# A change to a kernel

A Trainium2 kernel in raw Bass. Each change is traced through the code before it is run; then its result is given, and at the end why.

## The inputs

The reference program's inputs, by name, type and shape:

~~~text
L0_attn_hidden_states: float32 [2, 1024, 512]
L0_attn_Wq: float32 [384, 512]
L0_attn_Wk: float32 [384, 512]
L0_attn_Wv: float32 [384, 512]
L0_attn_Wo: float32 [512, 384]
L0_attn_Wb: float32 [6, 512]
L0_attn_Wa: float32 [6, 512]
L0_attn_Wg: float32 [384, 512]
L0_attn_conv_q: float32 [384, 4]
L0_attn_conv_k: float32 [384, 4]
L0_attn_conv_v: float32 [384, 4]
L0_attn_o_norm_w: float32 [64]
L0_attn_A_log: float32 [6]
L0_attn_dt_bias: float32 [6]
L0_ffn_gate_W_packed: int32 [4096, 256]
L0_ffn_gate_scales: float32 [4096, 16]
L0_ffn_up_W_packed: int32 [4096, 256]
L0_ffn_up_scales: float32 [4096, 16]
L0_ffn_down_W_packed: int32 [512, 2048]
L0_ffn_down_scales: float32 [512, 128]
L1_attn_wq_d: float32 [512, 64]
L1_attn_wkv_d: float32 [512, 64]
L1_attn_wq_u: float32 [64, 256]
L1_attn_wk_u: float32 [64, 256]
L1_attn_wv_u: float32 [64, 512]
L1_attn_wo: float32 [512, 512]
L1_ffn_w_gate: float32 [512, 2048]
L1_ffn_w_up: float32 [512, 2048]
L1_ffn_w_down: float32 [2048, 512]
~~~

## The kernel

This version passes the check below. Parts that the changes do not touch are left out, as marked.

~~~python
from contextlib import ExitStack
import numpy as np
import concourse.bass as bass
from concourse import mybir
F32 = mybir.dt.float32
F32R = mybir.dt.float32r
F16 = mybir.dt.float16
BF16 = mybir.dt.bfloat16
I32 = mybir.dt.int32
ALU = mybir.AluOpType
ACT = mybir.ActivationFunctionType
AX = mybir.AxisListType
P = 128
BATCH, SEQ, DIM = 2, 1024, 512
TOKENS = BATCH * SEQ
TILES = TOKENS // P
KT = DIM // P
TB = 512
# ... lines 19 to 22 left out
    def __init__(self, nc, prefix, give_back=False):
        self.nc, self.prefix, self.stack = nc, prefix, ExitStack()
# ... lines 25 to 33 left out
    def sb(self, name, shape, dt=F32):
        return self.stack.enter_context(self.nc.sbuf_tensor(f"{self.prefix}_{name}", shape, dt))
    def ps(self, name, shape, dt=F32):
        return self.stack.enter_context(self.nc.psum_tensor(f"{self.prefix}_{name}", shape, dt))
    def sem(self, name):
        self.sems.append(self.nc.alloc_semaphore(name=f"{self.prefix}_{name}"))
        return self.sems[-1]
# ... lines 41 to 50 left out
def normalise(nc, prefix, stream, ident, feat_hi, feat_lo, feature_tiles, arrivals=None,
              prefetch=None):
    with Scope(nc, prefix) as s:
# ... lines 54 to 57 left out
        BUFFERS = 4
        normed = s.sb("normed", [P, BUFFERS, DIM])
        turned = [s.ps(f"turned{b}", [P, KT, P]) for b in range(BUFFERS)]
# ... lines 61 to 63 left out
        hi_done, lo_done = s.sem("hi_done"), s.sem("lo_done")
# ... lines 65 to 100 left out
            def low(i, b):
                dve.wait_ge(hi_done, i + 1)
                cols = bass.ts(i, P)
                dve.tensor_tensor(feat_lo[:, :, cols], turned[b][:], feat_hi[:, :, cols].bitcast(F32),
                                  ALU.subtract).then_inc(lo_done, 1)
# ... lines 106 to 142 left out
    words, scale, loaded = staging
    sp.dma_start(words[:], codes[bass.ds(group, 1), :, :].rearrange("g p c -> (g p) c")).then_inc(loaded, 16)
    src = scales[bass.ds(group, 1), :, :]
    rows = bass.AP(tensor=src.tensor, offset=src.offset,
                   ap=[[FP4_COLS, P // 16], [0, 16], [1, FP4_COLS]])
    sp.dma_start(scale[:], rows).then_inc(loaded, 16)
def nvfp4_feed_forward(nc, stream, feat_hi, feat_lo, codes, scales, staging):
    words, scale, loaded = staging
# ... lines 151 to 317 left out
KEY = HEADS0 * HEAD_DIM0
CT = KEY // P
CHUNK = P
CHUNKS = SEQ // CHUNK
# ... lines 322 to 332 left out
def project_conv(nc, feat_hi, feat_lo, w_qkv, conv_w, qkv, prefetch):
    with Scope(nc, "pc") as s:
# ... lines 335 to 339 left out
        rows = [s.sb(f"rows{q}", [P, BATCH, SEQ]) for q in range(3)]
# ... lines 341 to 369 left out
        def _(act):
# ... lines 371 to 379 left out
            def body(tile, first, last):
                for q in range(3):
# ... lines 382 to 385 left out
                    for blk in range(BLOCKS):
                        act.wait_ge(product_done, 4 * n + blk + 13)
                        b, half = divmod(blk, SEQ // TB)
# ... lines 389 to 399 left out
        def _(dve):
# ... lines 401 to 407 left out
            def body(tile, last):
                for q in range(3):
# ... lines 410 to 414 left out
                    row = rows[q][:]
                    for i in range(CONV):
                        at = 3 * CONV * tile + CONV * q + i
                        tap = taps[:, bass.ds(at, 1)]
                        src = padded[:, q, :, i:i + SEQ]
# ... lines 420 to 444 left out
def gates_and_decays(nc, feat_hi, feat_lo, w32, rows, arrived, gate, beta, decay):
    with Scope(nc, "gd") as s:
# ... lines 447 to 490 left out
        def _(dve):
# ... lines 492 to 499 left out
            def weight(i):
                dve.wait_ge(silu_done, i + 1)
                row = gate[:, bass.ds(i, 1), 0:KEY]
# ... lines 503 to 528 left out
            spread = rate[:].rearrange("p (o h) -> p o h", o=1).broadcast_to([P, TILES, HEADS0])
# ... lines 530 to 532 left out
def delta_rule(nc, stream, ident, mask, hidden, qkv, beta, decay, w_out):
    with Scope(nc, "dr", give_back=True) as s:
# ... lines 535 to 574 left out
        turned, sums_done, dlog_done, fm_turned, kk_done, qk_done, t0_turned = (
            s.sem(x) for x in ("turned", "sums_done", "dlog_done", "fm_turned", "kk_done", "qk_done", "t0_turned"))
        y_ps, z_ps, w_ps, u_ps, o_ps, state_ps, o_turned, out_ps = (
# ... lines 578 to 581 left out
        summed, normed, scaled, small, a_done, att_done, tt_done, y_done, t_done = (
# ... lines 583 to 610 left out
        def _(sp):
            sp.dma_start(w32, w_out.rearrange("(k p) n -> p k n", p=P)).then_inc(arrived, 16)
            def load(c):
                for b in range(BATCH):
                    cols = slice(b * SEQ + c * CHUNK, b * SEQ + (c + 1) * CHUNK)
                    sp.dma_start(raw[c % 2][:, b], qkv[:, :, cols].rearrange("i p t -> p i t")).then_inc(raw_in[c % 2], 16)
            load(0)
            for c in range(CHUNKS):
# ... lines 619 to 622 left out
                for b in range(BATCH):
                    sp.wait_ge(gated, 2 * c + b + 1)
                    rows = hidden[(b * CHUNKS + c) * P:(b * CHUNKS + c + 1) * P, :]
# ... lines 626 to 713 left out
        def _(dve):
# ... lines 715 to 733 left out
            def add_output(c):
                dve.wait_ge(residual_in, 32 * c + 32)
                for b in range(BATCH):
                    dve.wait_ge(out_ps, 2 * c + b + 1)
                    row = stream[:, tile_of(b, c), :]
                    bank = banks[6 + b][:].rearrange("p (o n) -> p o n", o=1)
                    dve.tensor_tensor(row, row, bank, ALU.add).then_inc(written, 1)
            def chunk(c, first):
# ... lines 742 to 790 left out
                for b in range(BATCH):
                    dve.wait_ge(u_ps, 2 * c + b + 1)
                    own = slice(HEADS0 * b, HEADS0 * (b + 1))
# ... lines 794 to 818 left out
                for b in range(BATCH):
                    row = o_n[:, b:b + 1, :]
# ... lines 821 to 827 left out
        def _(pe):
# ... lines 829 to 843 left out
            def chunk(c, pair, u, first):
# ... lines 845 to 878 left out
                for kind, done in ((0, kk_done), (1, qk_done)):
                    pe.wait_ge(fm_done, 6 * c + 6)
                    for i in (0, 1, 2, 3, 4, 5, 6, 7, 8, 10, 9, 11):
# ... lines 882 to 888 left out
                        if i in (6, 7, 11):
                            last.then_inc(done, 1)
# ... lines 891 to 971 left out
def delta_attention(nc, stream, ident, mask, arrivals, hidden, w_qkv, conv_w, w_gate, head_rows, w_out):
    with Scope(nc, "da") as keep:
        qkv = nc.dram_tensor("qkv", (3 * CT, P, TOKENS), F32).ap()
        beta, decay = keep.sb("beta", [P, TILES, HEADS0]), keep.sb("decay", [P, TILES, HEADS0])
        with Scope(nc, "daf") as f:
# ... lines 977 to 983 left out
            project_conv(nc, feat_hi, feat_lo, w_qkv, conv_w, qkv, gate_loads)
            gates_and_decays(nc, feat_hi, feat_lo, gate_w, gate_rows, gate_in, stream, beta, decay)
        delta_rule(nc, stream, ident, mask, hidden, qkv, beta, decay, w_out)
HEADS1, HALF, HEAD_DIM1, LATENT = 16, 16, 32, 64
# ... lines 988 to 994 stand in the diff
        wd32 = s.sb("wd32", [P, KT, P])
        wv32 = s.sb("wv32", [P, DIM])
        wd_hi, wd_lo = s.sb("wd_hi", [P, KT, P], F32R), s.sb("wd_lo", [P, KT, P], F32R)
        wv_hi, wv_lo = s.sb("wv_hi", [P, DIM], F32R), s.sb("wv_lo", [P, DIM], F32R)
        lat_ps = [s.ps(f"lat{b}", [P, TB]) for b in range(2)]
        val_ps = [s.ps(f"val{b}", [P, DIM]) for b in range(2)]
        arrived = s.sem("arrived")
# ... lines 1002 to 1013 stand in the diff
            sp.dma_start(wv32[KV, :], w_value).then_inc(arrived, 16)
        @block.scalar
        def _(act):
            act.wait_ge(arrived, 32)
            act.copy(wd_hi[:], wd32[:]).then_inc(w_hi_done, 1)
            act.copy(wv_hi[KV, :], wv32[KV, :]).then_inc(w_hi_done, 1)
            for b in range(BLOCKS):
                act.wait_ge(lat_done, b + 1)
# ... lines 1022 to 1029 stand in the diff
            dve.tensor_tensor(wd_lo[:], wd32[:], wd_hi[:].bitcast(F32), ALU.subtract).then_inc(w_lo_done, 1)
            dve.tensor_tensor(wv_lo[KV, :], wv32[KV, :], wv_hi[KV, :].bitcast(F32),
                              ALU.subtract).then_inc(w_lo_done, 1)
            for b in range(BLOCKS):
                dve.wait_ge(hi_done, b + 1)
# ... lines 1035 to 1044 stand in the diff
            pe.wait_ge(w_lo_done, 2)
            for b in range(BLOCKS):
                if b >= 2:
                    pe.wait_ge(lo_done, b - 1)
                cols = slice(b * TB, (b + 1) * TB)
                for kt in range(KT):
                    last = matmul3(pe, lat_ps[b % 2][:], wd_hi[:, kt, :], wd_lo[:, kt, :],
                                   feat_hi[:, kt, cols], feat_lo[:, kt, cols], kt == 0, kt == KT - 1)
                last.then_inc(lat_done, 1)
            for i in range(TILES):
# ... lines 1055 to 1065 stand in the diff
        tables = s.sb("tables", [P, 2, SEQ])
        part = s.sb("part", [P, 4, SEQ])
        rot = s.sb("rot", [P, 2, SEQ])
        rot_hi, rot_lo = s.sb("rot_hi", [P, 2, SEQ], F32R), s.sb("rot_lo", [P, 2, SEQ], F32R)
        product = [s.ps(f"product{b}", [P, 2, TB]) for b in range(4)]
        arrived, wu_hi_done, wu_lo_done = s.sem("arrived"), s.sem("wu_hi_done"), s.sem("wu_lo_done")
# ... lines 1072 to 1078 stand in the diff
                body(n, n // QUADS, n % QUADS)
        @block.sync
# ... lines 1081 to 1094 stand in the diff
        def _(pe):
            pe.sem_inc(proj_done, 4)
            pe.wait_ge(wu_lo_done, 1)
            def body(n, b, quad):
# ... lines 1099 to 1108 left out
        def _(dve):
            dve.wait_ge(wu_hi_done, 1)
            dve.tensor_tensor(wu_lo[:], wu32[:], wu_hi[:].bitcast(F32), ALU.subtract).then_inc(wu_lo_done, 1)
            dve.sem_inc(part_done, 4)
            def low(n):
                dve.wait_ge(rot_hi_done, n + 1)
                dve.tensor_tensor(rot_lo[:, n % 2, :], rot[:, n % 2, :], rot_hi[:, n % 2, :].bitcast(F32),
                                  ALU.subtract).then_inc(rot_lo_done, 1)
# ... lines 1117 to 1128 left out
        def _(pool):
            def body(n, b, quad):
                pool.wait_ge(part_done, 2 * n + 6)
                pool.wait_ge(stored[quad % 2], 32 * (QUADS // 2 * b + quad // 2) + 32)
                pool.tensor_tensor(rot[:, quad % 2, :], part[:, 2 * (n % 2), :], part[:, 2 * (n % 2) + 1, :], ALU.add).then_inc(rot_done, 1)
            passes(pool, body)
        @block.scalar
        def _(act):
            act.wait_ge(arrived, 32)
            act.copy(wu_hi[:], wu32[:]).then_inc(wu_hi_done, 1)
            def body(n, b, quad):
# ... lines 1140 to 1179 stand in the diff
                body(n, False, False)
# ... lines 1181 to 1356 stand in the diff
                scores = k_scores if prologue and t % 2 else q_scores
                if not prologue:
                    pe.wait_ge(max_done, T * g + t)
                elif T * g + t >= 2:
                    pe.wait_ge(max_done, T * g + t - 1)
                for half in range(2):
                    last = pe.matmul(scores[:, half, :], q_stack[j][:, t * P:(t + 1) * P],
                                     k_stack[j][:, half * TB:(half + 1) * TB], start=True, stop=True)
                last.then_inc(a_done, 1)
# ... lines 1366 to 1376 stand in the diff
                    last = pe.matmul(k_scores[:, half, :], k_stack[j][:, t * P:(t + 1) * P],
                                     q_stack[j][:, half * TB:(half + 1) * TB], start=True, stop=True)
                last.then_inc(b_done, 1)
# ... lines 1380 to 1407 stand in the diff
                    g = QUAD * n + j
                    early = first and j == 0
                    for t in range(T):
                        ahead, tile = divmod(t + AHEAD, T)
                        if t == 5 and not early:
                            if not (last and j == QUAD - 1):
                                pe.wait_ge(top_copied, g + 2)
# ... lines 1415 to 1425 left out
            turn_top(0, 0, True)
            for t in range(AHEAD - T):
                query_scores(1, 0, 1, t, True)
            pe.wait_ge(max_done, AHEAD)
# ... lines 1430 to 1438 stand in the diff
        w_hi, w_lo = s.sb("w_hi", [P, kts, DIM], F32R), s.sb("w_lo", [P, kts, DIM], F32R)
        source = s.sb("source", [P, 2, width])
# ... lines 1441 to 1447 stand in the diff
        block = s.block()
# ... lines 1449 to 1455 stand in the diff
                with pool.Fori(0, QTILES // 2) as pair:
                    for b in range(2):
                        tile = 2 * pair + b
                        pool.wait_ge(turned_done, QTILES * sequence + tile + 1)
                        src = mixed[:, bass.ts(sequence, QUADS), bass.ds(tile, 1), :].rearrange("p q o d -> p (q o) d")
                        pool.tensor_copy(source[:, b, :].rearrange("p (q d) -> p q d", q=QUADS), src)\
                            .then_inc(source_done, 1)
        @block.scalar
        def _(act):
            act.wait_ge(arrived, 16)
            act.copy(w_hi[:], w32[:]).then_inc(w_hi_done, 1)
            with act.Fori(0, TILES // 4) as i:
                for b in range(4):
                    act.wait_ge(turned_done, 4 * i + b + 3)
                    act.wait_ge(out_done, 4 * i + b + 1)
                    act.copy(x_hi[:, b], turned[b][:]).then_inc(hi_done, 1)
        @block.vector
        def _(dve):
            dve.wait_ge(w_hi_done, 1)
            dve.tensor_tensor(w_lo[:], w32[:], w_hi[:].bitcast(F32), ALU.subtract).then_inc(w_lo_done, 1)
            dve.sem_inc(lo_done, 4)
            dve.sem_inc(added, 2)
            def low(i, b):
                dve.wait_ge(hi_done, i + 1)
                dve.tensor_tensor(x_lo[:, b], turned[b][:], x_hi[:, b].bitcast(F32),
                                  ALU.subtract).then_inc(lo_done, 1)
            def add(i, b):
                dve.wait_ge(out_done, i + 5)
                tile = stream[:, bass.ds(i, 1), :]
                dve.tensor_tensor(tile, tile, out_ps[b % 2][:], ALU.add).then_inc(added, 1)
            def body(i, last):
                for pair in range(2):
                    for b in (2 * pair, 2 * pair + 1):
                        if not (last and pair):
                            low(4 * i + b + 2, (b + 2) % 4)
                    for b in (2 * pair, 2 * pair + 1):
# ... lines 1492 to 1498 stand in the diff
        @block.tensor
        def _(pe):
            pe.sem_inc(turned_done, 2)
            pe.sem_inc(out_done, 4)
            pe.wait_ge(w_lo_done, 1)
            def turn(i, b):
                pe.wait_ge(source_done, i + 1)
                pe.wait_ge(lo_done, i + 1)
# ... lines 1507 to 1509 left out
            def product(i, b):
                pe.wait_ge(lo_done, i + 5)
# ... lines 1512 to 1515 left out
                last.then_inc(out_done, 1)
# ... lines 1517 to 1522 left out
                        product(4 * i + b, b)
            for b in range(2):
                turn(b, b)
            with pe.Fori(0, TILES // 4 - 1) as i:
# ... lines 1527 to 1547 stand in the diff
def load_sparse(sp, staged, arrived, weights, group, part):
    sp.dma_start(staged[part % 2][:], weights[group, part]).then_inc(arrived[part], 16)
def sparse_feed_forward(nc, stream, feat_hi, feat_lo, weights, staged, arrived, out):
    with Scope(nc, "sp") as s:
        WIDE = 4 * DIM
# ... lines 1553 to 1572 left out
        def _(sp):
            def load(group, part):
                load_sparse(sp, staged, arrived, weights, group, part)
# ... lines 1576 to 1584 left out
            for tb in range(BLOCKS):
                sp.wait_ge(added, SUB * (BLOCKS * (SPARSE_GROUPS - 1) + tb + 2))
                rows = out[tb * TB:(tb + 1) * TB, :].rearrange("(i p) d -> p i d", p=P)
                sp.dma_start(rows, stream[:, tb * SUB:(tb + 1) * SUB, :]).then_inc(stored, 16)
            sp.wait_ge(stored, 16 * BLOCKS)
        @block.vector
        def _(dve):
# ... lines 1592 to 1594 left out
            def low_weights(g, part):
                dve.wait_ge(w_hi_done, 3 * g + part + 1)
                dve.tensor_tensor(w_lo[part][:], staged[part % 2][:], w_hi[part][:].bitcast(F32),
                                  ALU.subtract).then_inc(w_lo_done, 1)
            def add(n, tb):
                for j in range(SUB):
                    dve.wait_ge(down_done, SUB * (n + 1) + j + 1)
                    tile = stream[:, tb * SUB + j, :]
                    dve.tensor_tensor(tile, tile, down_ps[j][:], ALU.add).then_inc(added, 1)
            def body(g, first, last):
                for tb in range(BLOCKS):
# ... lines 1606 to 1616 left out
                    for a, at in ((0, 0), (1, 3), (2, 5)):
                        count = 3 - a
# ... lines 1619 to 1638 left out
                    dve.tensor_tensor(h_lo[:], hidden[:], h_hi[:].bitcast(F32), ALU.subtract).then_inc(h_lo_done, 1)
# ... lines 1640 to 1680 left out
        def _(pe):
# ... lines 1682 to 1697 left out
            def down(n, g, tb):
# ... lines 1699 to 1701 left out
                for j in range(SUB):
                    pe.wait_ge(added, SUB * n + j + 1)
                    rows = slice(j * P, (j + 1) * P)
# ... lines 1705 to 1720 left out
def four_sublayers(nc, hidden, ident_in, masks_in, w_qkv, conv_w, w_gate, head_rows, w_out0, codes, scales,
                   w_down1, w_value1, w_up1, cos_sin, w_out1, w_sparse, out):
    with Scope(nc, "k") as s:
        stream = s.sb("stream", [P, TILES, DIM])
        ident = s.sb("ident", [P, P])
        arrived = [s.sem(f"arrived{q}") for q in range(BLOCKS)]
        constants_in = s.sem("constants_in")
        with Scope(nc, "l0") as l0:
            mask = l0.sb("mask", [P, N_MASKS, P])
            with nc.Block() as block:
                @block.sync
                def _(sp):
                    for q in range(BLOCKS):
                        rows = hidden[q * TB:(q + 1) * TB, :].rearrange("(i p) d -> p i d", p=P)
# ... lines 1735 to 1755 left out
def rotary_tables():
    inverse = (1.0 / 10000.0 ** (np.arange(0, HALF, 2, dtype=np.float32) / HALF)).astype(np.float32)
# ... lines 1758 to 1773 left out
def nvfp4_layout(x):
    def rows(a):
# ... lines 1776 to 1787 left out
        at = slice(side * LATENT, (side + 1) * LATENT)
        for which, cols in enumerate((w, w[..., swapped])):
# ... lines 1790 to 1820 left out
~~~

## The check

Each version is built for the chip and then run in the instruction-level simulator with its race detector on. The run must end, and the outputs must be finite and agree with the reference within bounds. A version can fail by a data race, a semaphore race, a deadlock, NaN or inf, wrong values, a read of memory that it has not written, or a refusal by the build. The simulator fills memory that was never written with NaN and refuses most reads of bytes that still belong to an earlier tile.

## Change 1, to the kernel above

~~~diff
--- before.py
+++ after.py
@@ -988,7 +988,6 @@
 QUAD = 4
 QUADS = HEADS1 // QUAD
 QTILES = SEQ // P
-PARKED = 4 * SEQ // DIM
 STACK = 4 * HALF
 def latents(nc, feat_hi, feat_lo, w_down, w_value, lat_hi, lat_lo, values):
     with Scope(nc, "lat") as s:
@@ -1002,12 +1001,12 @@
         w_hi_done, w_lo_done = s.sem("w_hi_done"), s.sem("w_lo_done")
         lat_done, val_done = s.sem("lat_done"), s.sem("val_done")
         hi_done, lo_done = s.sem("hi_done"), s.sem("lo_done")
-        val_hi_done, val_lo_done = s.sem("val_hi_done"), s.sem("val_lo_done")
+        val_copied = s.sem("val_copied")
         block = s.block()
         KV = slice(LATENT, 2 * LATENT)
-        def values_of(i, half):
+        def values_of(i):
             b, tile = divmod(i, QTILES)
-            return values[:, QUADS * b:QUADS * (b + 1), tile, :, half * HEAD_DIM1:(half + 1) * HEAD_DIM1]
+            return values[:, QUADS * b:QUADS * (b + 1), tile, :, :]
         @block.sync
         def _(sp):
             sp.dma_start(wd32[:], w_down.rearrange("(k p) n -> p k n", p=P)).then_inc(arrived, 16)
@@ -1022,8 +1021,8 @@
                 act.copy(lat_hi[:, b * TB:(b + 1) * TB], lat_ps[b % 2][:]).then_inc(hi_done, 1)
             for i in range(TILES):
                 act.wait_ge(val_done, i + 1)
-                act.copy(values_of(i, 0), val_ps[i % 2][:].rearrange("p (q h d) -> p q h d", q=QUADS, h=QUAD))\
-                   .then_inc(val_hi_done, 1)
+                act.copy(values_of(i), val_ps[i % 2][:].rearrange("p (q h d) -> p q h d", q=QUADS, h=QUAD))\
+                   .then_inc(val_copied, 1)
         @block.vector
         def _(dve):
             dve.wait_ge(w_hi_done, 2)
@@ -1035,10 +1034,6 @@
                 cols = slice(b * TB, (b + 1) * TB)
                 dve.tensor_tensor(lat_lo[:, cols], lat_ps[b % 2][:], lat_hi[:, cols].bitcast(F32),
                                   ALU.subtract).then_inc(lo_done, 1)
-            for i in range(TILES):
-                dve.wait_ge(val_hi_done, i + 1)
-                dve.tensor_tensor(values_of(i, 1), val_ps[i % 2][:].rearrange("p (q h d) -> p q h d", q=QUADS, h=QUAD),
-                                  values_of(i, 0).bitcast(F32), ALU.subtract).then_inc(val_lo_done, 1)
         @block.tensor
         def _(pe):
             pe.wait_ge(w_hi_done, 2)
@@ -1055,11 +1050,11 @@
                 if i % SUB == 0:
                     pe.wait_ge(lo_done, i // SUB + 1)
                 if i >= 2:
-                    pe.wait_ge(val_lo_done, i - 1)
+                    pe.wait_ge(val_copied, i - 1)
                 cols = slice(i * P, (i + 1) * P)
                 matmul3(pe, val_ps[i % 2][:], lat_hi[KV, cols], lat_lo[KV, cols], wv_hi[KV, :], wv_lo[KV, :],
                         True, True).then_inc(val_done, 1)
-def rotated_heads(nc, lat_hi, lat_lo, w_up, cos_sin, rotated, parked_space, parked):
+def rotated_heads(nc, lat_hi, lat_lo, w_up, cos_sin, rotated):
     with Scope(nc, "rot") as s:
         wu32 = s.sb("wu32", [P, QUADS, 2 * P])
         wu_hi, wu_lo = s.sb("wu_hi", [P, QUADS, 2 * P], F32R), s.sb("wu_lo", [P, QUADS, 2 * P], F32R)
@@ -1072,7 +1067,6 @@
         proj_done, part_done, rot_done = s.sem("proj_done"), s.sem("part_done"), s.sem("rot_done")
         rot_hi_done, rot_lo_done = s.sem("rot_hi_done"), s.sem("rot_lo_done")
         stored = [s.sem(f"stored{x}") for x in range(2)]
-        parked_done = s.sem("parked_done")
         block = s.block()
         def passes(engine, body):
             for n in range(BATCH * QUADS):
@@ -1081,14 +1075,12 @@
         def _(sp):
             sp.dma_start(wu32[:], w_up.rearrange("q p n -> p q n")).then_inc(arrived, 16)
             sp.dma_start(tables[:], cos_sin).then_inc(arrived, 16)
-            sp.dma_start(parked, parked_space).then_inc(parked_done, 16)
             for x in range(2):
                 sp.sem_inc(stored[x], 32)
             for n in range(BATCH * QUADS):
                 for which, half, done in ((0, rot_hi, rot_hi_done), (1, rot_lo, rot_lo_done)):
                     sp.wait_ge(done, n + 1)
                     sp.dma_start(rotated[n, which], half[:, n % 2, :].bitcast(F32)).then_inc(stored[n % 2], 16)
-            sp.wait_ge(parked_done, 16)
             for x in range(2):
                 sp.wait_ge(stored[x], 32 * BATCH * QUADS // 2 + 32)
         @block.tensor
@@ -1140,40 +1132,48 @@
                 act.wait_ge(rot_done, n + 1)
                 act.copy(rot_hi[:, quad % 2, :], rot[:, quad % 2, :]).then_inc(rot_hi_done, 1)
             passes(act, body)
-OUT_ROWS = 2 * HEAD_DIM1 + 1
-OUT_COLS = OUT_ROWS + 1
-LOW_POOL = 768
+SPLIT = 768
+PROBS = QTILES
+OUT_ROWS = 2 * HEAD_DIM1 + 2
+OUT_COLS = HEAD_DIM1 + 1
 AHEAD = QTILES + 4
 BEHIND = 3
-def softmax_heads(nc, ident, values, rotated, parked_space, mixed):
+def softmax_heads(nc, ident, values, rotated, mixed):
     with Scope(nc, "att") as s:
         q_stack = [s.sb(f"q_stack{j}", [P, SEQ], F32R) for j in range(QUAD)]
         k_stack = [s.sb(f"k_stack{j}", [P, SEQ], F32R) for j in range(QUAD)]
         top = [s.sb(f"top{b}", [P, STACK + QTILES]) for b in range(2)]
-        top_rows = s.sb("top_rows", [P, P])
-        head_values = s.sb("head_values", [P, 2, QTILES, P], F32R)
-        probs = parked_space.rearrange("p i d -> p (i d)").rearrange("p (t n) -> p t n", t=4)
-        p_hi, p_lo = s.sb("p_hi", [P, 4, SEQ], F32R), s.sb("p_lo", [P, 4, SEQ], F32R)
-        out_t = s.sb("out_t", [P, 2, TB])
+        top_rows = s.sb("top_rows", [P, P], F32R)
+        split_values = s.sb("split_values", [P, 2, QTILES, P], F32R)
+        whole_values = s.sb("whole_values", [P, 2, QTILES, P])
+        probs = s.sb("probs", [P, PROBS, SEQ])
+        p_hi, p_lo = s.sb("p_hi", [P, 4, SPLIT], F32R), s.sb("p_lo", [P, 4, SPLIT], F32R)
+        out_t = s.sb("out_t", [P, SEQ])
+        fold = s.sb("fold", [P, OUT_COLS])
         inverse = s.sb("inverse", [P, QTILES])
-        parts = s.sb("parts", [P, 2, QTILES, HEAD_DIM1])
         q_scores, k_scores = s.ps("q_scores", [P, 2, TB]), s.ps("k_scores", [P, 2, TB])
-        out_ps = [s.ps(f"out{b}", [P, TB]) for b in range(2)]
-        turned = s.ps("turned", [P, 2, TB])
+        out_first, out_rest = s.ps("out_first", [P, TB]), s.ps("out_rest", [P, 2, TB])
+        turned = s.ps("turned", [P, TB])
         loaded = [s.sem(f"loaded{j}") for j in range(QUAD)]
         ones_done = s.sem("ones_done")
-        a_done, max_done, top_turned, top_done = (s.sem(x) for x in ("a_done", "max_done", "top_turned", "top_done"))
-        b_done, exp_done, hi_done, lo_dve, lo_pool = (s.sem(x) for x in ("b_done", "exp_done", "hi_done", "lo_dve", "lo_pool"))
-        top_copied = s.sem("top_copied")
-        values_ready, out_done, copied_act, copied_dve = (s.sem(x) for x in ("values_ready", "out_done", "copied_act", "copied_dve"))
-        out_turned, inverse_done, parts_done, mixed_done = (s.sem(x) for x in ("out_turned", "inverse_done", "parts_done", "mixed_done"))
+        a_done, max_done, top_turned, top_copied, top_done = (
+            s.sem(x) for x in ("a_done", "max_done", "top_turned", "top_copied", "top_done"))
+        b_done, exp_done, hi_done, lo_done = (s.sem(x) for x in ("b_done", "exp_done", "hi_done", "lo_done"))
+        v_hi_done, v_lo_done, v_whole_done = (s.sem(x) for x in ("v_hi_done", "v_lo_done", "v_whole_done"))
+        out_done, copied_act, copied_dve = (s.sem(x) for x in ("out_done", "copied_act", "copied_dve"))
+        out_turned, inverse_done, mixed_done = (s.sem(x) for x in ("out_turned", "inverse_done", "mixed_done"))
         block = s.block()
         PASSES = BATCH * QUADS
+        HEADS = QUAD * PASSES
         TURN = 4
-        SPREADS = ((0, 3), (3, 6), (6, 8))
         T = QTILES
         TOP = slice(STACK, STACK + T)
-        ZEROS = slice(P - P // 4, P - P // 4 + T)
+        TOP_ROW = slice(STACK, STACK + 1)
+        ZERO_ROW = slice(P - P // 4, P - P // 4 + 1)
+        REST = TB // 2
+        ONES_MADE = 11 + 3 * QUAD
+        def values_of(n, j):
+            return values[:, bass.ds(n, 1), :, j, :].rearrange("p o t d -> p (o t) d")
         def passes(engine, body):
             body(0, True, False)
             with engine.Fori(1, PASSES - 1) as n:
@@ -1181,176 +1181,167 @@
             body(PASSES - 1, False, True)
         @block.sync
         def _(sp):
-            sp.wait_ge(ones_done, 5 + 3 * QUAD)
-            for n in range(PASSES):
-                for j in range(QUAD):
-                    if n:
-                        sp.wait_ge(b_done, T * (QUAD * (n - 1) + j + 1))
-                    for first, dst, which, copies in ((0, q_stack[j], 0, 0), (0, q_stack[j], 1, 0),
-                                                      (LATENT, k_stack[j], 0, P * SEQ), (LATENT, k_stack[j], 1, P * SEQ)):
-                        at = rotated[n, 0 if copies else which, first + HALF * j:first + HALF * (j + 1), :]
-                        src = bass.AP(tensor=at.tensor, offset=at.offset, ap=[[copies, 2], [SEQ, HALF], [1, SEQ]])
-                        rows = slice(which * STACK // 2, (which + 1) * STACK // 2)
-                        sp.dma_start(dst[rows, :].bitcast(F32), src).then_inc(loaded[j], 16)
-                    sp.dma_start(q_stack[j][TOP, :].bitcast(F32), k_stack[j][ZEROS, :].bitcast(F32)).then_inc(loaded[j], 16)
+            sp.wait_ge(ones_done, ONES_MADE)
+            def load(n, j):
+                for first, dst, which, copies in ((0, q_stack[j], 0, 0), (0, q_stack[j], 1, 0),
+                                                  (LATENT, k_stack[j], 0, P * SEQ), (LATENT, k_stack[j], 1, P * SEQ)):
+                    at = rotated[n, 0 if copies else which, first + HALF * j:first + HALF * (j + 1), :]
+                    src = bass.AP(tensor=at.tensor, offset=at.offset, ap=[[copies, 2], [SEQ, HALF], [1, SEQ]])
+                    rows = slice(which * STACK // 2, (which + 1) * STACK // 2)
+                    sp.dma_start(dst[rows, :].bitcast(F32), src).then_inc(loaded[j], 16)
+                sp.dma_start(q_stack[j][TOP_ROW, :].bitcast(F32), k_stack[j][ZERO_ROW, :].bitcast(F32))\
+                  .then_inc(loaded[j], 16)
+            def place_top(g):
+                sp.wait_ge(top_copied, g + 1)
+                row = q_stack[g % QUAD][TOP_ROW, :].rearrange("r (t q) -> r t q", t=T)
+                sp.dma_start(row.bitcast(F32), top_rows[TOP, :].bitcast(F32)).then_inc(top_done, 16)
+            for j in range(QUAD):
+                load(0, j)
+            place_top(0)
+            for g in range(HEADS):
+                if g + 1 < HEADS:
+                    place_top(g + 1)
+                if g + QUAD < HEADS:
+                    sp.wait_ge(b_done, T * (g + 1))
+                    load(g // QUAD + 1, g % QUAD)
         @block.gpsimd
         def _(pool):
-            def low(n, j, t):
-                at = T * (QUAD * n + j) + t
+            def low(at, slot, buffer):
                 pool.wait_ge(hi_done, at + 1)
-                pool.tensor_tensor(p_lo[:, t % 4, 0:LOW_POOL], probs[:, t % 4, 0:LOW_POOL],
-                                   p_hi[:, t % 4, 0:LOW_POOL].bitcast(F32), ALU.subtract).then_inc(lo_pool, 1)
-            def add_parts(n, j):
-                g = QUAD * n + j
-                pool.wait_ge(parts_done, 2 * g + 2)
-                dst = mixed[:, bass.ds(n, 1), :, HEAD_DIM1 * j:HEAD_DIM1 * (j + 1)].rearrange("p o t d -> p (o t) d")
-                pool.tensor_tensor(dst, parts[:, 0], parts[:, 1], ALU.add).then_inc(mixed_done, 1)
+                pool.tensor_tensor(p_lo[:, buffer, :], probs[:, slot, 0:SPLIT],
+                                   p_hi[:, buffer, :].bitcast(F32), ALU.subtract).then_inc(lo_done, 1)
+            def low_values(g, n, j):
+                pool.wait_ge(v_hi_done, g + 1)
+                pool.tensor_tensor(split_values[:, j % 2, :, HEAD_DIM1:2 * HEAD_DIM1], values_of(n, j),
+                                   split_values[:, j % 2, :, 0:HEAD_DIM1].bitcast(F32),
+                                   ALU.subtract).then_inc(v_lo_done, 1)
+            pool.wait_ge(ones_done, ONES_MADE)
+            low_values(0, 0, 0)
             def body(n, first, last):
                 for j in range(QUAD):
+                    g = QUAD * n + j
                     for t in range(T):
-                        low(n, j, t)
-                        if t == 4 and not (first and j < 2):
-                            add_parts(n + (j - 2) // QUAD, (j - 2) % QUAD)
+                        low(T * g + t, t, t % 4)
+                        if t == 5 and not (last and j == QUAD - 1):
+                            low_values(g + 1, n + (j + 1) // QUAD, (j + 1) % QUAD)
             passes(pool, body)
-            for j in (QUAD - 2, QUAD - 1):
-                add_parts(PASSES - 1, j)
         @block.scalar
         def _(act):
             act.preload_act_table(ACT.Exp)
+            def high_values(g, n, j, first):
+                if not first:
+                    act.wait_ge(out_done, T * (g - 1))
+                act.copy(split_values[:, j % 2, :, 0:HEAD_DIM1], values_of(n, j)).then_inc(v_hi_done, 1)
             def copy_out(g, first):
                 act.wait_ge(out_done, T * (g + 1))
                 if not first:
                     act.wait_ge(out_turned, g)
-                act.copy(out_t[0:OUT_COLS, 0, :], out_ps[0][0:OUT_COLS, :]).then_inc(copied_act, 1)
-            def high(at, t, first):
+                act.copy(out_t[:, 0:TB], out_first[:]).then_inc(copied_act, 1)
+            def high(at, slot, buffer, first):
                 act.wait_ge(exp_done, at + 1)
                 if not first:
                     act.wait_ge(out_done, at - 3)
-                act.copy(p_hi[:, t % 4, :], probs[:, t % 4, :]).then_inc(hi_done, 1)
+                act.copy(p_hi[:, buffer, :], probs[:, slot, 0:SPLIT]).then_inc(hi_done, 1)
             def body(n, first, last):
                 for j in range(QUAD):
                     g = QUAD * n + j
+                    early = first and j == 0
                     for t in range(T):
                         at = T * g + t
-                        early = first and j == 0
                         act.wait_ge(b_done, at + 1)
-                        if not (early and t < 4):
-                            act.wait_ge(lo_dve, at - 3)
-                            act.wait_ge(lo_pool, at - 3)
-                        act.activation(probs[:, t % 4, :], k_scores[:], ACT.Exp).then_inc(exp_done, 1)
+                        if not (early and t < PROBS):
+                            act.wait_ge(out_done, at - PROBS + 1)
+                        act.activation(probs[:, t, :], k_scores[:], ACT.Exp).then_inc(exp_done, 1)
                         if t == BEHIND and not early:
                             copy_out(g - 1, first and j == 1)
                         if not (early and t == 0):
-                            high(at - 1, (t - 1) % T, early and t < 5)
+                            high(at - 1, (t - 1) % T, (t - 1) % 4, early and t < 5)
+                        if t == BEHIND + 1 and not (last and j == QUAD - 1):
+                            high_values(g + 1, n + (j + 1) // QUAD, (j + 1) % QUAD, early)
+            act.wait_ge(ones_done, ONES_MADE)
+            high_values(0, 0, 0, True)
             passes(act, body)
-            high(T * QUAD * PASSES - 1, T - 1, False)
-            copy_out(QUAD * PASSES - 1, False)
+            high(T * HEADS - 1, T - 1, (T - 1) % 4, False)
+            copy_out(HEADS - 1, False)
         @block.vector
         def _(dve):
             ones = probs[:, 0, :]
             dve.memset(ones, 1.0).then_inc(ones_done, 1)
             for b in range(2):
                 dve.memset(top[b][:], 0.0).then_inc(ones_done, 1)
-            by_query = turned[:, :, 0:T // 2 * OUT_COLS].rearrange("p a (t d) -> p a t d", d=OUT_COLS)
-            by_tile = "p (a t) d -> p a t d"
-            dve.wait_ge(ones_done, 3)
-            for buffer in range(2):
-                dve.memset(head_values[:, buffer].bitcast(F32), 0.0).then_inc(ones_done, 1)
+            dve.memset(fold[:], 0.0).then_inc(ones_done, 1)
+            dve.memset(split_values[:].bitcast(F32), 0.0).then_inc(ones_done, 1)
+            dve.memset(whole_values[:], 0.0).then_inc(ones_done, 1)
             for j in range(QUAD):
                 dve.memset(q_stack[j][P // 2:, :].bitcast(F32), 0.0).then_inc(ones_done, 1)
                 dve.memset(k_stack[j][P // 2:, :].bitcast(F32), 0.0).then_inc(ones_done, 1)
-            dve.wait_ge(ones_done, 5 + 2 * QUAD)
+            dve.wait_ge(ones_done, 6 + 2 * QUAD)
             for j in range(QUAD):
-                dve.tensor_copy(k_stack[j][TOP, :], ones[TOP, :]).then_inc(ones_done, 1)
-            extra = head_values[:, :, :, 2 * HEAD_DIM1:OUT_COLS].rearrange("p b t x -> p (b t) x")
-            dve.tensor_copy(extra, ones[:, 0:4 * T].rearrange("p (t x) -> p t x", x=2)).then_inc(ones_done, 1)
-            def values_of(n, j, buffer):
-                dve.tensor_copy(head_values[:, buffer, :, 0:2 * HEAD_DIM1],
-                                 values[:, bass.ds(n, 1), :, j, :].rearrange("p o t d -> p (o t) d"))\
-                    .then_inc(values_ready, 1)
+                dve.tensor_copy(k_stack[j][TOP_ROW, :], ones[TOP_ROW, :]).then_inc(ones_done, 1)
+            for target in (split_values, whole_values):
+                sums = target[:, :, :, 2 * HEAD_DIM1:OUT_ROWS].rearrange("p b t x -> p (b t) x")
+                dve.tensor_copy(sums, ones[:, 0:4 * T].rearrange("p (t x) -> p t x", x=2)).then_inc(ones_done, 1)
+            for half in range(2):
+                rows = slice(half * HEAD_DIM1, (half + 1) * HEAD_DIM1)
+                dve.tensor_copy(fold[rows, 0:HEAD_DIM1], ident[rows, rows]).then_inc(ones_done, 1)
+            dve.tensor_copy(fold[TOP_ROW, HEAD_DIM1:OUT_COLS], ones[TOP_ROW, 0:1]).then_inc(ones_done, 1)
+            def whole(g, n, j, first):
+                if not first:
+                    dve.wait_ge(out_done, T * (g - 1))
+                dve.tensor_copy(whole_values[:, j % 2, :, 0:HEAD_DIM1], values_of(n, j)).then_inc(v_whole_done, 1)
             def maximum(g, buffer, t, first, scores=q_scores):
                 if t == 0 and not first:
                     dve.wait_ge(top_turned, g - 1)
                 dve.wait_ge(a_done, T * g + t + 1)
                 dve.tensor_reduce(top[buffer][:, STACK + t:STACK + t + 1], scores[:], AX.XY, ALU.max,
                                   negate=True).then_inc(max_done, 1)
-            def copy_top(g):
+            def copy_top(g, first):
                 dve.wait_ge(top_turned, g + 1)
-                if not (isinstance(g, int) and g == 0):
-                    dve.wait_ge(top_done, len(SPREADS) * g)
-                dve.tensor_copy(top_rows[TOP, :], turned[TOP, 0, 0:P]).then_inc(top_copied, 1)
-            def spread_top(g, j, piece):
-                dve.wait_ge(top_copied, g + 1)
-                tiles = slice(*SPREADS[piece])
-                count = tiles.stop - tiles.start
-                source = top_rows[TOP, :].unsqueeze(1).broadcast_to([T, count, P])
-                own = ident[TOP, STACK + tiles.start:STACK + tiles.stop].unsqueeze(2).broadcast_to([T, count, P])
-                dve.tensor_tensor(q_stack[j][TOP, :].rearrange("r (t q) -> r t q", t=T)[:, tiles, :], source, own,
-                                  ALU.mult).then_inc(top_done, 1)
-            def low(at, t):
-                dve.wait_ge(hi_done, at + 1)
-                dve.tensor_tensor(p_lo[:, t % 4, LOW_POOL:], probs[:, t % 4, LOW_POOL:],
-                                  p_hi[:, t % 4, LOW_POOL:].bitcast(F32), ALU.subtract).then_inc(lo_dve, 1)
+                if not first:
+                    dve.wait_ge(top_done, 16 * g)
+                dve.tensor_copy(top_rows[TOP, :], turned[TOP, 0:P]).then_inc(top_copied, 1)
             def copy_out(g, first):
                 dve.wait_ge(out_done, T * (g + 1))
                 if not first:
                     dve.wait_ge(out_turned, g)
-                dve.tensor_copy(out_t[0:OUT_COLS, 1, :], out_ps[1][0:OUT_COLS, :]).then_inc(copied_dve, 1)
-            def invert_sums(g, first):
+                dve.tensor_copy(out_t[:, TB:].rearrange("p (a q) -> p a q", a=2), out_rest[:, :, 0:REST])\
+                   .then_inc(copied_dve, 1)
+            by_query = turned[:, 0:T * OUT_COLS].rearrange("p (t d) -> p t d", d=OUT_COLS)
+            def normalise_head(g, n, j):
                 dve.wait_ge(out_turned, g + 1)
-                if not first:
-                    dve.wait_ge(parts_done, 2 * g)
-                dve.reciprocal(inverse[:].rearrange("p (a t) -> p a t", a=2), by_query[:, :, :, OUT_ROWS - 1])\
-                   .then_inc(inverse_done, 1)
-            def normalise_part(g, x, first):
+                dve.reciprocal(inverse[:], by_query[:, :, HEAD_DIM1]).then_inc(inverse_done, 1)
                 dve.wait_ge(inverse_done, g + 1)
-                if not first:
-                    dve.wait_ge(mixed_done, g)
-                spread = inverse[:].unsqueeze(2).broadcast_to([P, T, HEAD_DIM1]).rearrange(by_tile, a=2)
-                dve.tensor_tensor(parts[:, x].rearrange(by_tile, a=2),
-                                  by_query[:, :, :, HEAD_DIM1 * x:HEAD_DIM1 * (x + 1)], spread,
-                                  ALU.mult).then_inc(parts_done, 1)
+                dst = mixed[:, bass.ds(n, 1), :, HEAD_DIM1 * j:HEAD_DIM1 * (j + 1)].rearrange("p o t d -> p (o t) d")
+                dve.tensor_tensor(dst, by_query[:, :, 0:HEAD_DIM1],
+                                  inverse[:].unsqueeze(2).broadcast_to([P, T, HEAD_DIM1]), ALU.mult).then_inc(mixed_done, 1)
             def body(n, first, last):
                 for j in range(QUAD):
                     g = QUAD * n + j
                     early = first and j == 0
                     for t in range(T):
-                        if not (early and t < 2):
-                            low(T * g + t - 2, (t - 2) % T)
                         ahead, tile = divmod(t + AHEAD, T)
-                        if t == 0:
-                            values_of(n, j, j % 2)
-                        if t == 1 and not (first and j < 2):
-                            invert_sums(g - 2, first and j == 2)
-                            normalise_part(g - 2, 0, first and j == 2)
-                        if t == 2 and not (first and j < 2):
-                            normalise_part(g - 2, 1, first and j == 2)
                         if t == BEHIND and not early:
                             copy_out(g - 1, first and j == 1)
-                        if t > TURN and not (last and j == QUAD - 1):
-                            spread_top(g + 1, (j + 1) % QUAD, t - TURN - 1)
                         if not (last and j + ahead >= QUAD):
                             maximum(g + ahead, (j + ahead) % 2, tile, first and j + ahead < 2)
                         if t == TURN and not (last and j == QUAD - 1):
-                            copy_top(g + 1)
+                            copy_top(g + 1, False)
+                        if t == BEHIND + 2 and not (last and j == QUAD - 1):
+                            whole(g + 1, n + (j + 1) // QUAD, (j + 1) % QUAD, early)
+                        if t == T - 2 and not early:
+                            normalise_head(g - 1, n - (j == 0), (j - 1) % QUAD)
+            whole(0, 0, 0, True)
             for t in range(T):
                 maximum(0, 0, t, True, (q_scores, k_scores)[t % 2])
-            copy_top(0)
-            for piece in range(len(SPREADS)):
-                spread_top(0, 0, piece)
+            copy_top(0, True)
             for t in range(AHEAD - T):
                 maximum(1, 1, t, True, (q_scores, k_scores)[t % 2])
             passes(dve, body)
-            for t in (T - 2, T - 1):
-                low(T * (QUAD * PASSES - 1) + t, t)
-            copy_out(QUAD * PASSES - 1, False)
-            for g in (QUAD * PASSES - 2, QUAD * PASSES - 1):
-                invert_sums(g, False)
-                for x in range(2):
-                    normalise_part(g, x, False)
+            copy_out(HEADS - 1, False)
+            normalise_head(HEADS - 1, PASSES - 1, QUAD - 1)
         @block.tensor
         def _(pe):
-            pe.wait_ge(ones_done, 5 + 3 * QUAD + 1)
+            pe.wait_ge(ones_done, ONES_MADE)
             def query_scores(g, n, j, t, prologue=False):
                 if t == 0:
                     pe.wait_ge(loaded[j], 80 * (n + 1))
@@ -1366,11 +1357,11 @@
             def turn_top(g, buffer, first):
                 pe.wait_ge(max_done, T * (g + 1))
                 if not first:
-                    pe.wait_ge(parts_done, 2 * (g - 2))
-                pe.transpose(turned[0:STACK + T, 0, 0:P], top[buffer][:], ident[:]).then_inc(top_turned, 1)
+                    pe.wait_ge(mixed_done, g - 2)
+                pe.transpose(turned[0:STACK + T, 0:P], top[buffer][:], ident[:]).then_inc(top_turned, 1)
             def key_scores(g, j, t, first):
                 if t == 0:
-                    pe.wait_ge(top_done, len(SPREADS) * (g + 1))
+                    pe.wait_ge(top_done, 16 * g + 16)
                 if not (first and t == 0):
                     pe.wait_ge(exp_done, T * g + t)
                 for half in range(2):
@@ -1380,28 +1371,28 @@
             def output(g, buffer, t, first):
                 at = T * g + t
                 if t == 0:
-                    pe.wait_ge(values_ready, g + 1)
+                    pe.wait_ge(v_lo_done, g + 1)
+                    pe.wait_ge(v_whole_done, g + 1)
                     if not first:
                         pe.wait_ge(copied_act, g)
                         pe.wait_ge(copied_dve, g)
                 pe.wait_ge(hi_done, at + 1)
-                pe.wait_ge(lo_dve, at + 1)
-                pe.wait_ge(lo_pool, at + 1)
-                for which, part in enumerate((p_hi, p_lo)):
-                    for half in range(2):
-                        last = pe.matmul(out_ps[half][:], head_values[:, buffer, t, :],
-                                         part[:, t % 4, half * TB:(half + 1) * TB],
-                                         start=(t == 0 and which == 0), stop=(t == T - 1 and which == 1))
-                last.then_inc(out_done, 1)
+                for part, done in ((p_hi, None), (p_lo, lo_done)):
+                    if done:
+                        pe.wait_ge(done, at + 1)
+                    start, stop = t == 0 and part is p_hi, t == T - 1 and part is p_lo
+                    pe.matmul(out_first[:], split_values[:, buffer, t, :], part[:, t % 4, 0:TB], start=start, stop=stop)
+                    pe.matmul(out_rest[:, 0, 0:REST], split_values[:, buffer, t, :], part[:, t % 4, TB:], start=start, stop=stop)
+                pe.matmul(out_rest[:, 1, 0:REST], whole_values[:, buffer, t, :], probs[:, t, SPLIT:],
+                          start=t == 0, stop=t == T - 1).then_inc(out_done, 1)
             def turn_out(g, first):
                 if not first:
-                    pe.wait_ge(parts_done, 2 * g)
+                    pe.wait_ge(mixed_done, g)
                 pe.wait_ge(copied_act, g + 1)
                 pe.wait_ge(copied_dve, g + 1)
                 for t in range(T):
-                    half, at = divmod(t, T // 2)
-                    last = pe.transpose(turned[:, half, at * OUT_COLS:(at + 1) * OUT_COLS],
-                                        out_t[0:OUT_COLS, half, at * P:(at + 1) * P], ident[0:OUT_COLS, 0:OUT_COLS])
+                    last = pe.matmul(turned[:, t * OUT_COLS:(t + 1) * OUT_COLS], out_t[:, t * P:(t + 1) * P], fold[:],
+                                     start=True, stop=True)
                 last.then_inc(out_turned, 1)
             def body(n, first, last):
                 for j in range(QUAD):
@@ -1430,9 +1421,9 @@
             key_scores(0, 0, 0, True)
             passes(pe, body)
             for t in range(T - BEHIND, T):
-                output(QUAD * PASSES - 1, 1, t, False)
-            turn_out(QUAD * PASSES - 1, False)
-def project_out(nc, prefix, stream, ident, mixed, w_out, width, parked_space, parked):
+                output(HEADS - 1, 1, t, False)
+            turn_out(HEADS - 1, False)
+def project_out(nc, prefix, stream, ident, mixed, w_out, width):
     kts = width // P
     with Scope(nc, prefix) as s:
         w32 = s.sb("w32", [P, kts, DIM])
@@ -1441,7 +1432,6 @@
         x_hi, x_lo = s.sb("x_hi", [P, 4, kts, P], F32R), s.sb("x_lo", [P, 4, kts, P], F32R)
         turned = [s.ps(f"turned{b}", [P, kts, P]) for b in range(4)]
         out_ps = [s.ps(f"out{b}", [P, DIM]) for b in range(2)]
-        restored = s.sem("restored")
         arrived, w_hi_done, w_lo_done = s.sem("arrived"), s.sem("w_hi_done"), s.sem("w_lo_done")
         source_done, turned_done = s.sem("source_done"), s.sem("turned_done")
         hi_done, lo_done, out_done, added = (s.sem(x) for x in ("hi_done", "lo_done", "out_done", "added"))
@@ -1449,7 +1439,6 @@
         @block.sync
         def _(sp):
             sp.dma_start(w32[:], w_out.rearrange("(k p) n -> p k n", p=P)).then_inc(arrived, 16)
-            sp.dma_start(parked_space, parked).then_inc(restored, 16)
         @block.gpsimd
         def _(pool):
             with pool.Fori(0, BATCH) as sequence:
@@ -1492,7 +1481,6 @@
                         add(4 * i + b, b)
             for b in range(2):
                 low(b, b)
-            dve.wait_ge(restored, 16)
             with dve.Fori(0, TILES // 4 - 1) as i:
                 body(i, False)
             body(TILES // 4 - 1, True)
@@ -1527,21 +1515,19 @@
                 body(i, False)
             body(TILES // 4 - 1, True)
 def latent_attention(nc, stream, ident, w_down, w_value, w_up, cos_sin, w_out):
-    parked = nc.dram_tensor("parked", (P, PARKED, DIM), F32).ap()
-    parked_space = stream[:, 0:PARKED, :]
     rotated = nc.dram_tensor("rotated", (BATCH * QUADS, 2, P, SEQ), F32).ap()
     with Scope(nc, "la") as keep:
-        values = keep.sb("values", [P, BATCH * QUADS, QTILES, QUAD, 2 * HEAD_DIM1], F32R)
+        values = keep.sb("values", [P, BATCH * QUADS, QTILES, QUAD, HEAD_DIM1])
         with Scope(nc, "lal") as l:
             lat_hi, lat_lo = l.sb("lat_hi", [P, TOKENS], F32R), l.sb("lat_lo", [P, TOKENS], F32R)
             with Scope(nc, "laf") as f:
                 feat_hi, feat_lo = f.sb("feat_hi", [P, KT, TOKENS], F32R), f.sb("feat_lo", [P, KT, TOKENS], F32R)
                 normalise(nc, "n1a", stream, ident, feat_hi, feat_lo, feature_tiles_plain)
                 latents(nc, feat_hi, feat_lo, w_down, w_value, lat_hi, lat_lo, values)
-            rotated_heads(nc, lat_hi, lat_lo, w_up, cos_sin, rotated, parked_space, parked)
+            rotated_heads(nc, lat_hi, lat_lo, w_up, cos_sin, rotated)
         mixed = keep.sb("mixed", [P, BATCH * QUADS, QTILES, QUAD * HEAD_DIM1])
-        softmax_heads(nc, ident, values, rotated, parked_space, mixed)
-        project_out(nc, "po1", stream, ident, mixed, w_out, DIM, parked_space, parked)
+        softmax_heads(nc, ident, values, rotated, mixed)
+        project_out(nc, "po1", stream, ident, mixed, w_out, DIM)
 SPARSE_HIDDEN = 2048
 SPARSE_GROUP = 4 * P
 SPARSE_GROUPS = SPARSE_HIDDEN // SPARSE_GROUP
~~~

### Trace

1. Hunks in order.
- `PARKED` goes.
- `latents`: one `val_copied` semaphore; `values_of(i)` is `[P,4,4,32]`; the DVE value loop goes.
- `rotated_heads`, `project_out`, `latent_attention`: the parking of `stream` in DRAM goes; `values` becomes F32, half as wide.
- `softmax_heads`: `probs` gets 8 own slots; `p_hi`/`p_lo` hold 768 columns; new `split_values`, `whole_values`, `fold`, `out_first`, `out_rest`; `turned` is one bank; the maximum reaches row 64 of `q_stack` by DMA on SP; Pool makes every `p_lo` and the low values; DVE normalises straight into `mixed`.

2. `latents`. ACT waits `val_done` i+1, copies `val_ps[i % 2]` and raises `val_copied`; PE for i=2 waits `val_copied` 1, for i=15 waits 14. Value i-2 has then left the bank. 512 columns equal 4·4·32. The removed DVE waits guarded only the removed subtraction.

3. Parking. Are the bytes of `stream` still intact for `add`? `probs` is now `s.sb("probs", ...)`, so nothing in `softmax_heads` writes `stream`, and `restored` had nothing else to protect.

4. SBUF in bytes while `softmax_heads` runs. Outside: stream 32768, ident 512, values 8·8·4·32·4 = 32768, mixed 32768; 98816. Inside: q and k stacks 32768, top 576, top_rows 512, split 8192, whole 8192, probs 32768, p_hi and p_lo 24576, out_t 4096, fold 132, inverse 32; 111844. Total 210660. The Trainium skill's SBUF page leaves about 208 KiB, 212992. The old version by the same count: 131584 outside and 80992 inside, 212576. The new peak is smaller than one that fitted, so unseen residents change nothing.

5. PSUM: q_scores 2, k_scores 2, out_first 1, out_rest 2, turned 1: eight banks. `turned` must hold T·OUT_COLS = 8·33 = 264 of 512 columns. `out_rest[:, 0, 0:REST]` and `[:, 1, 0:REST]` lie in separate banks, so their `start` flags cannot clear each other's bits; the PSUM page makes the clear bank-wide per quadrant. In `turn_out` every matmul has `start=True`, and the clearing removes bits, not data, so earlier columns survive.

6. `ones_done`: ones 1, top 3, fold 4, split 5, whole 6, stacks 14 (the DVE wait is 6+8 = 14), k ones 18, sums 20, fold halves 22, fold sum 23. ONES_MADE = 11+12 = 23. Does the first Exp overwrite `ones` in slot 0 too early? ACT waits 23, after every reader of `ones`. Pool, SP and PE also wait 23.

7. Contents. `split_values` columns 0:32 high, 32:64 low, 64:66 ones, the rest zero. `whole_values` columns 0:32 whole, 32:64 zero, 64:66 ones. `fold` adds rows 0:32 and 32:64 into columns 0:32, and row 64 into column 32; row 65 meets zero. The output has all 128 rows written, so `out_t[:, ...]` carries no NaN. 512+256 split columns plus 256 whole columns make 1024, matching the `out_t` layout.

8. The maximum. `turn_top` puts -max at partitions 64:72 of `turned`; `copy_top` rounds it to `top_rows`; SP writes `row.rearrange("r (t q) -> r t q", t=T)` from `[8, 128]`. Source order t, q is the query order. The shapes differ as ranks `[1,8,128]` and `[8,128]`; the load's source ap `[2,16,1024]` against `[32,1024]` shows that rank need not match. Row 64 of k is ones and rows 65 up are zero, so one row replaces eight. Row 64 of q is zero for the query scores because each load copies `ZERO_ROW` there.

9. Can two `place_top` DMAs share `top_done` counts in flight? `copy_top(g)` waits `top_done` 16g, and `place_top(g)` waits that copy. So one is in flight at a time, and 16g+16 is met only by the full increment. It also protects `top_rows` from overwriting.

10. Can the zero row race with `place_top`? `load(g // QUAD + 1, ...)` waits `b_done` T(g+1); those products waited `top_done` 16g+16. `loaded[j]` rises 5·16 = 80 per pass, as PE expects. `place_top(g)` follows all query products of g through max_done, top_turned and top_copied.

11. SP order, for deadlock. `place_top(g+1)` needs DVE's copy at head g, t=4. Before it SP waited `b_done` T·g, met by key scores of head g-1. Queries for head g+2 start at t=4 of head g; their load was issued in SP iteration g-2, after b_done T(g-1). No cycle.

12. `probs` reuse: Exp for at waits `out_done` at-7, so output at-8 is finished, which itself waited `hi_done` and `lo_done`; PE, Pool and ACT readers are all covered. For at=8 the wait is 1. `p_hi`: at=4 waits out_done 1. Does `p_lo` lack a wait of its own? Pool waits `hi_done` at+1, whose copy waited out_done at-3; that closes it.

13. Values buffers: for head g+1 ACT and DVE wait out_done T·g, so head g-1, the last user of that buffer, is done; PE issues its last output at t=2 of head g under BEHIND=3. Pool follows `v_hi_done`. PE waits `v_lo_done` and `v_whole_done` g+1.

14. `turned`, one bank shared. At head g, `turn_top(g+1)` waits mixed_done g-1: head g-2, whose turn was last, has been read. `turn_out(g-1)` waits mixed_done g-1 and the printed `top_copied, g + 2`. DVE's `normalise_head(g-1)` at t=6 waits out_turned g; PE needs for this DVE's t=3 copy_out and t=4 copy_top, both earlier. No collision and no cycle shows. The body's call sites at lines 1415 to 1425 are left out.

15. The removed `parts_done` wait before `reciprocal`: may it overwrite `inverse` while the previous multiply reads? `out_turned` g+1 follows `turn_out(g)`, which waited mixed_done g; the previous multiply is complete. The read of `inverse` after it is guarded by `inverse_done`.

16. Operands. Pool touches SBUF only; the normalising multiply has one PSUM input; the engine copies (not the DMAs) start at the same partition on both sides. `n - (j == 0)` subtracts a Python bool from a loop value; it acts as 0 or 1, giving the right slice of `mixed`, and `at - 3` already shows subtraction. Nothing printed refuses it.

17. Tail: `high(255, 7, 3)`, output t=5..7, copies of head 31, `turn_out(31)`, `normalise_head(31, 7, 3)`; heads 0 to 30 were written in the bodies at t=6. All of `mixed` is written.

18. Weighing: no fault was found. The riskiest new access is the DMA into row 64 of `q_stack`, closed by `pe.wait_ge(top_done, 16 * g + 16)` and `dve.wait_ge(top_done, 16 * g)`. Remaining doubt lies in builder acceptance and the unseen call sites. The forecast is a pass.

Verdict before the run: it passes the check (chance of passing: 82 in 100).

### Result

The version passed the check. It also gave the right result on a Trainium2 chip.

## Why change 1 passed

A near version deadlocked:

~~~text
DeadlockException: Deadlock detected!
simulate(): machine quiescent with 35 timeline(s) still parked — deadlock:
  core 0 I-10686: parked on SemWait { wait: SyncWait { sync_type: semaphore, id: 205, ant_name: Some("att_mixed_done"), wait_mode: sem_ge_imm, wait_value: Some(2), wait_reg: None }, receive_overhead_ns: 29 }
  core 0 I-8499: parked on SemWait { wait: SyncWait { sync_type: semaphore, id: 191, ant_name: Some("att_top_copied"), wait_mode: sem_ge_imm, wait_value: Some(4), wait_reg: None }, receive_overhead_ns: 0 }
[cut]
~~~

From that version to this one:

~~~diff
--- before.py
+++ after.py
@@ -1358,5 +1358,5 @@
                 pe.wait_ge(max_done, T * (g + 1))
                 if not first:
-                    pe.wait_ge(mixed_done, g - 1)
+                    pe.wait_ge(mixed_done, g - 2)
                 pe.transpose(turned[0:STACK + T, 0:P], top[buffer][:], ident[:]).then_inc(top_turned, 1)
             def key_scores(g, j, t, first):
~~~

The shared bank `turned` is where this could most easily have broken. At head g, PE turns the maxima of head g+1 into it. DVE reads head g-1 out of it only later, at `t == T - 2`, after `copy_top(g + 1)` at `t == TURN`. `pe.wait_ge(mixed_done, g - 2)`, called with g+1, asks for g-1 normalised heads. Those are heads 0 to g-2, the last already turned, so the bank is free and nothing still to come is needed.

The near version had `mixed_done, g - 1`, which asks for head g-1 too. That head's `normalise_head` stands behind `copy_top(g + 1)`, which waits for the very `turn_top` that PE is holding back. This is a cycle by the code's program order.

The message fits: `att_mixed_done` wait 2 is likely PE at `turn_top` of head 3, and `att_top_copied` wait 4 is likely SP in `place_top(3)`. The message does not name the engines, and its list is cut. Stopping first at head 3 suggests that the unprinted call exempts head 2 through `first`. On the chip the passing version gave the right result; no chip run of the near version is shown.

The trace in hindsight. The forecast was right. Step 14 decided it: "`turn_top(g+1)` waits mixed_done g-1", together with the DVE order copy at t=3, `copy_top` at t=4 and `normalise_head` at t=6. Recounted, these hold, as do the SBUF total 210660, `ONES_MADE` 23, the `probs` wait of 1 at at=8 and the tail's heads.

Steps 13 and 14 rest partly on PE's call sites, which are left out. Step 18 put the most risk on the row-64 DMA; the near run shows a closer edge at `mixed_done`, which step 14 had closed. The result settles the doubts over builder acceptance and those call sites for this version.

To carry over. When two users share a PSUM bank and one waits on a count raised by another engine, check that the count asks only for work that stands, in that engine's program order, before the instruction that needs this user's result; one count too many closes a cycle.
